# A change to a kernel

A Trainium2 kernel in Tile for eight cores. Each change is traced through the code before it is run; then its result is given, and at the end why.

## The inputs

From the reference program:

~~~python
kernel_name = 'mk_adaln_d1_jaxref_r8_be7687'
~~~

The reference program's inputs, by name, type and shape, before any split over the cores:

~~~text
L0_attn_out: bfloat16 [16, 512, 128]
L0_attn_W_write: bfloat16 [128, 128]
L0_attn_W_read: bfloat16 [128, 128]
L0_attn_decay: bfloat16 [2]
L0_attn_log_alpha: bfloat16 [2]
L0_ffn_router_w: bfloat16 [8, 128]
L0_ffn_w1: bfloat16 [8, 256, 128]
L0_ffn_b1: bfloat16 [8, 256]
L0_ffn_w2: bfloat16 [8, 128, 256]
L0_ffn_b2: bfloat16 [8, 128]
L0_c: bfloat16 [16, 128]
L0_wmod: bfloat16 [128, 768]
~~~

## The kernel

This version passes the check below.

~~~python
import concourse.bass as bass
from concourse import mybir
from concourse.libnrt import PhysicalAddress, logical_to_physical_core_id
from concourse.replica_groups import get_dma_mask_from_physical
ALL = ("core_a", "core_b", "hbm")
BF = mybir.dt.bfloat16
F32 = mybir.dt.float32
ACT = mybir.ActivationFunctionType
ALU = mybir.AluOpType
POOL = mybir.EngineType.Pool
SP = mybir.EngineType.SP
def input_shard_spec():
    return {
        "L0_attn_out": (ALL, None, None),
        "L0_c": (ALL, None),
    }
def _chip(arm):
    base = arm.logical - arm.logical % 8
    phys = [logical_to_physical_core_id(base + r, arm.node_id_4) for r in range(8)]
    return arm.logical % 8, phys
def kernel(tc, ins, outs):
    nc = tc.nc
    out = outs[0]
    x_d = ins["L0_attn_out"]
    groups = [list(range(8))]
    V, A, G_, T = nc.vector, nc.scalar, nc.gpsimd, nc.tensor
    with (
        tc.sbuf_pool(name="const", bufs=1) as cp,
        tc.sbuf_pool(name="work", bufs=2) as wp,
        tc.sbuf_pool(name="hmp", bufs=8) as hp,
        tc.sbuf_pool(name="hsp", bufs=4) as hsp,
        tc.psum_pool(name="acc", bufs=1) as accp,
        tc.psum_pool(name="big", bufs=2) as pp,
        tc.psum_pool(name="mmp", bufs=4) as mp,
        tc.tile_pool(name="dr", bufs=1, space=bass.MemoryType.DRAM) as dp,
    ):
        recv = [dp.tile([7, n, 128], BF, name=f"recv{i}") for i, n in enumerate((512, 256, 256))]
        osb = cp.tile([128, 8, 128], BF, name="osb")
        def ps(name, dt=F32, n=512):
            return pp.tile([128, n], dt, name=name, tag="big")
        def pm(name, dt=F32, n=512):
            return mp.tile([128, n], dt, name=name, tag="mm")
        x = [cp.tile([128, 4, 128], BF, name=f"x{b}") for b in range(2)]
        cst = cp.tile([2, 128], BF, name="cst")
        rwst = cp.tile([8, 128], BF, name="rwst")
        b2st = cp.tile([8, 128], BF, name="b2st")
        b1st = cp.tile([8, 256], BF, name="b1st")
        dec = cp.tile([128, 2], BF, name="dec")
        lal = cp.tile([128, 2], BF, name="lal")
        wmod = cp.tile([128, 768], BF, name="wmod")
        wwr = cp.tile([128, 128], BF, name="wwr")
        wrd = cp.tile([128, 128], BF, name="wrd")
        w1n = cp.tile([128, 8, 2, 128], BF, name="w1n")
        w2n = cp.tile([128, 8, 256], BF, name="w2n")
        w1v = ins["L0_ffn_w1"][:, :, :].rearrange("e (p c) d -> p e c d", c=2)
        w2v = ins["L0_ffn_w2"][:, :, :].rearrange("e h f -> h e f")
        sched = tc.manual_schedule()
        sched.__enter__()
        A.dma_start(out=dec[:], in_=ins["L0_attn_decay"][:].partition_broadcast(128))
        A.dma_start(out=wrd[:], in_=ins["L0_attn_W_read"][:, :])
        A.preload_act_table_set("natural_log_exp_and_others")
        for j in (0, 2):
            nc.sync.dma_start(out=x[0][:, j : j + 2, :], in_=x_d[0, 128 * j : 128 * j + 256, :].rearrange("(j p) d -> p j d", p=128))
        nc.sync.dma_start(out=wmod[:], in_=ins["L0_wmod"][:, :])
        nc.sync.dma_start(out=wwr[:], in_=ins["L0_attn_W_write"][:, :])
        nc.sync.dma_start(out=x[1][:], in_=x_d[1, :, :].rearrange("(j p) d -> p j d", p=128))
        for q in range(2):
            nc.sync.dma_start(out=w1n[:, 4 * q : 4 * q + 4, :, :], in_=w1v[:, 4 * q : 4 * q + 4, :, :])
        for q in range(2):
            nc.sync.dma_start(out=w2n[:, 4 * q : 4 * q + 4, :], in_=w2v[:, 4 * q : 4 * q + 4, :])
        zt = cp.tile([128, 512], BF, name="zt")
        V.memset(zt[:], 0.0)
        ident = cp.tile([128, 128], BF, name="ident")
        V.memset(ident[:], 1.0)
        epsc = cp.tile([128, 1], F32, name="epsc")
        V.memset(epsc[:], 1e-5)
        mhalf = cp.tile([128, 4], F32, name="mhalf")
        V.memset(mhalf[:], -0.5)
        hT = cp.tile([128, 2, 514], BF, name="hT")
        V.memset(hT[:, :, 0:2], 0.0)
        wrT = cp.tile([128, 2, 128], BF, name="wrT")
        V.memset(wrT[:], 0.0)
        ones = cp.tile([128, 128], BF, name="ones")
        V.memset(ones[:], 1.0)
        G_.dma_start(out=cst[:], in_=ins["L0_c"][:, :])
        G_.dma_start(out=lal[:], in_=ins["L0_attn_log_alpha"][:].partition_broadcast(128))
        G_.affine_select(out=ident[:], in_=ident[:], compare_op=ALU.is_equal, fill=0.0, base=0,
                         pattern=[[-1, 128]], channel_multiplier=1)
        diff = cp.tile([128, 128], F32, name="diff")
        G_.iota(diff[:], pattern=[[1, 128]], base=-1, channel_multiplier=-1, allow_small_or_imprecise_dtypes=True)
        kcol = cp.tile([128, 1], F32, name="kcol")
        G_.iota(kcol[:], pattern=[[0, 1]], base=127, channel_multiplier=-1, allow_small_or_imprecise_dtypes=True)
        ramp = cp.tile([128, 384], F32, name="ramp")
        G_.iota(ramp[:], pattern=[[1, 384]], base=0, channel_multiplier=0, allow_small_or_imprecise_dtypes=True)
        with tc.collective(replica_groups=groups, shared_outs=[t[:] for t in recv], sems=3) as cc:
            def warm(k, n=512):
                t = pm("warm")
                for _ in range(k):
                    T.matmul(t[:, 0:n], lhsT=zt[:, 0:128], rhs=zt[:, 0:n], start=True, stop=True)
            nmr = [cp.tile([128, 4], F32, name=f"nmr{b}") for b in range(2)]
            def norm_a(b, src, js):
                for j in js:
                    A.activation(xn[0][b][:, j, :], src[:, j, :], ACT.Identity, scale=rs[0][b][:, j : j + 1], bias=nmr[b][:, j : j + 1])
            def nmr_v(b):
                V.scalar_tensor_tensor(out=nmr[b][:], in0=mv[0][b][:, :, 0], scalar=-1.0, in1=rs[0][b][:], op0=ALU.mult, op1=ALU.mult)
            warm(5)
            st = [[cp.tile([128, 4, 6], F32, name=f"st{k}{b}") for b in range(2)] for k in range(2)]
            mv = [[cp.tile([128, 4, 2], F32, name=f"mv{k}{b}") for b in range(2)] for k in range(2)]
            rs = [[cp.tile([128, 4], F32, name=f"rs{k}{b}") for b in range(2)] for k in range(2)]
            xn = [[cp.tile([128, 4, 128], BF, name=f"xn{k}{b}") for b in range(2)] for k in range(2)]
            def bn(k, b, src, js=range(4)):
                for j in js:
                    V.bn_stats(out=st[k][b][:, j, :], in_=src[:, j, :])
            def aggr(k, b):
                for j in range(4):
                    V.bn_aggr(out=mv[k][b][:, j, :], in_=st[k][b][:, j, :])
            def rstd_ln(k, b):
                A.activation(rs[k][b][:], mv[k][b][:, :, 1], ACT.Ln, bias=epsc[:])
            def rstd_exp(k, b):
                A.activation(rs[k][b][:], rs[k][b][:], ACT.Exp, scale=-0.5)
            def rstd_pool(k, b):
                V.tensor_scalar(out=rs[k][b][:], in0=mv[k][b][:, :, 1], scalar1=1e-5, scalar2=None, op0=ALU.add)
                G_.tensor_tensor(out=rs[k][b][:], in0=rs[k][b][:], in1=mhalf[:], op=ALU.pow)
            def norm(k, b, src, js=range(4), eng=V):
                for j in js:
                    eng.tensor_scalar(out=xn[k][b][:, j, :], in0=src[:, j, :], scalar1=mv[k][b][:, j, 0:1],
                                      scalar2=rs[k][b][:, j : j + 1], op0=ALU.subtract, op1=ALU.mult)
            def trans(k, b):
                tp = ps("tp", BF)
                for j in range(4):
                    T.transpose(tp[:, 128 * j : 128 * j + 128], xn[k][b][:, j, :], ident[:])
                return tp
            edec = cp.tile([128, 2], F32, name="edec")
            nlg = cp.tile([128, 2], F32, name="nlg")
            lg = cp.tile([128, 2], F32, name="lg")
            lgc = cp.tile([128, 1], F32, name="lgc")
            cT = cp.tile([128, 2], F32, name="cT")
            sg = cp.tile([128, 2], F32, name="sg")
            sf = cp.tile([128, 2], F32, name="sf")
            sc = cp.tile([128, 2, 2], BF, name="sc")
            mod = cp.tile([128, 6, 2], F32, name="mod")
            opc = cp.tile([128, 6, 2], F32, name="opc")
            sgn = cp.tile([128, 6, 2], F32, name="sgn")
            clp = cp.tile([128, 6, 2], F32, name="clp")
            gat = cp.tile([128, 6, 2], F32, name="gat")
            al = cp.tile([128, 2], F32, name="al")
            M = cp.tile([128, 2, 128], F32, name="M")
            gp = cp.tile([128, 2], F32, name="gp")
            G = cp.tile([128, 3, 128], BF, name="G")
            dga = cp.tile([128, 2, 128], BF, name="dga")
            dgb = cp.tile([128, 2, 128], BF, name="dgb")
            A0 = cp.tile([128, 2, 128], BF, name="A0")
            Wc = cp.tile([128, 2, 2, 128], BF, name="Wc")
            rwT = cp.tile([128, 8], BF, name="rwT")
            b1T = cp.tile([128, 2, 8], F32, name="b1T")
            gbrow = cp.tile([128, 2, 128], F32, name="gbrow")
            W1T = cp.tile([128, 16, 128], BF, name="W1T")
            W2T = cp.tile([128, 16, 128], BF, name="W2T")
            CB = cp.tile([128, 8, 1024], BF, name="CB")
            h2T = cp.tile([128, 1024], BF, name="h2T")
            x1 = [accp.tile([128, 4, 128], F32, name=f"x1_{b}") for b in range(2)]
            x1s = cp.tile([128, 8, 128], F32, name="x1s")
            def evac(eng, o, i):
                if eng is A:
                    A.copy(o, i)
                else:
                    V.tensor_copy(out=o, in_=i)
            def ln1_out(b, tp):
                if b:
                    V.tensor_scalar(out=hT[:, b, 2:514], in0=tp[:], scalar1=opc[:, 1, b : b + 1], scalar2=mod[:, 0, b : b + 1],
                                    op0=ALU.mult, op1=ALU.add)
                    return
                A.activation(hT[:, b, 2:514], tp[:], ACT.Identity, scale=opc[:, 1, b : b + 1], bias=mod[:, 0, b : b + 1])
            def w_src(which, i):
                return w1n[:, i // 2, i % 2, :] if which == 1 else w2n[:, i // 2, i % 2 :: 2]
            def w_T(which, q, t):
                for i in range(8):
                    T.transpose(t[:, 128 * i : 128 * i + 128], w_src(which, 8 * q + i), ident[:])
            def w_ev(which, q, t, eng, half=None):
                dst = (W1T if which == 1 else W2T)[:, 8 * q : 8 * q + 8, :].rearrange("p a b -> p (a b)")
                sl = slice(0, 1024) if half is None else slice(512 * half, 512 * half + 512)
                evac(eng, dst[:, sl], t[:, sl])
            def build_small(alloc, eng):
                sp = alloc("st2", BF, 32)
                T.transpose(sp[:, 0:8], rwst[:], ident[0:8, 0:8])
                for c in range(2):
                    T.transpose(sp[:, 8 + 8 * c : 16 + 8 * c], b1st[:, c::2], ident[0:8, 0:8])
                evac(eng, rwT[:], sp[:, 0:8])
                evac(eng, b1T[:], sp[:, 8:24].rearrange("p (c k) -> p c k", c=2))
            def build_dgb():
                for b in range(2):
                    V.tensor_scalar(out=dgb[:, b, :], in0=ident[:], scalar1=gat[:, 5, b : b + 1], scalar2=None, op0=ALU.mult)
            gbt = {}
            def gbrow_m():
                gbt[0] = ps("gbp")
                T.matmul(gbt[0][:, 0:256], lhsT=ones[:], rhs=dgb[:].rearrange("p a b -> p (a b)"), start=True, stop=True)
            def gbrow_e():
                V.tensor_copy(out=gbrow[:].rearrange("p a b -> p (a b)"), in_=gbt[0][:, 0:256])
            def H(b, n, sh=0):
                return hT[:, b, 2 - sh + 128 * n : 130 - sh + 128 * n]
            hTg, wkg, vv, SM, Pm = {}, {}, {}, {}, {}
            def a_hTg(b, es=range(3)):
                for e in es:
                    t = wp.tile([128, 3 - e, 128], BF, name=f"hTg{e}")
                    G_.tensor_tensor(out=t[:], in0=hT[:, b, 2 + 128 * (e + 1) : 514].rearrange("p (n c) -> p n c", c=128),
                                     in1=G[:, e : e + 1, :].to_broadcast([128, 3 - e, 128]), op=ALU.mult)
                    hTg[b, e] = t
            wkt, ppt = {}, {}
            def a_wc(b, eng):
                evac(eng, Wc[:, b, :, :].rearrange("p h o -> p (h o)"), wct[b])
            wct = {}
            def a_wkm(b):
                wkt[b] = ps("wkp", F32, 384)
                for n in range(3):
                    T.matmul(wkt[b][:, 128 * n : 128 * n + 128], lhsT=H(b, n, 1), rhs=ident[:], start=(n == 0), stop=(n == 2))
            def a_wke(b):
                wkg[b] = wp.tile([128, 3, 2, 64], BF, name="wkg")
                V.tensor_tensor(out=wkg[b][:], in0=wkt[b][:].rearrange("p (n h d) -> p n h d", n=3, h=2),
                                in1=gp[:].unsqueeze(1).unsqueeze(3).to_broadcast([128, 3, 2, 64]), op=ALU.mult)
            vpt = {}
            def a_vm(b, q):
                if q == 0:
                    vv[b] = wp.tile([128, 4, 2, 128], BF, name="vv")
                vpt[b, q] = pm("vps")
                for n in range(2):
                    T.matmul(vpt[b, q][:, 256 * n : 256 * n + 256], lhsT=H(b, 2 * q + n),
                             rhs=Wc[:, b, :, :].rearrange("p h o -> p (h o)"), start=(n == 0), stop=(n == 1))
            def a_ve(b, eng, q):
                evac(eng, vv[b][:, 2 * q : 2 * q + 2, :, :].rearrange("p a h o -> p (a h o)"), vpt[b, q][:])
            spt = {}
            def a_sm(b):
                SM[b] = wp.tile([128, 2, 4, 128], BF, name="SM")
                spt[b] = [pm("sps")[:] for h in range(2)]
                for h in range(2):
                    a_sm1(b, h)
            def a_sm1(b, h):
                if b:
                    if h == 0:
                        SM[b] = wp.tile([128, 2, 4, 128], BF, name="SM")
                        spt[b] = {}
                    spt[b][h] = ps("sps")[:]
                sl = slice(64 * h, 64 * h + 64)
                for n in range(4):
                    T.matmul(spt[b][h][:, 128 * n : 128 * n + 128], lhsT=H(b, n, 1)[sl], rhs=H(b, n)[sl],
                             start=(n == 0), stop=(n == 3))
            def a_se(b):
                for h in range(2):
                    a_se1(b, h)
            def a_se1(b, h):
                    V.tensor_tensor(out=SM[b][:, h, :, :], in0=spt[b][h].rearrange("p (n c) -> p n c", n=4),
                                    in1=M[:, h : h + 1, :].to_broadcast([128, 4, 128]), op=ALU.mult)
            def a_pm(b):
                Pp = ppt[b] = ps("Pp", F32, 384)
                for n in range(3):
                    for h in range(2):
                        sl = slice(64 * h, 64 * h + 64)
                        T.matmul(Pp[sl, 128 * n : 128 * n + 128], lhsT=wkg[b][:, n, h, :], rhs=vv[b][:, n, h, :],
                                 start=(n == 0), stop=(n == 2))
            def a_pe(b, eng):
                Pm[b] = wp.tile([128, 3, 128], BF, name="Pm")
                evac(eng, Pm[b][:].rearrange("p a b -> p (a b)"), ppt[b][:])
            def a_x1a(b):
                X = x1[b]
                T.matmul(X[:].rearrange("p a b -> p (a b)"), lhsT=ident[:], rhs=x[b][:].rearrange("p a b -> p (a b)"),
                         start=True, stop=False)
                for n in range(4):
                    T.matmul(X[:, n, :], lhsT=H(b, n), rhs=dga[:, b, :], start=False, stop=False)
            def a_x1b(b):
                for h in range(2):
                    for n in range(4):
                        T.matmul(x1[b][:, n, :], lhsT=SM[b][:, h, n, :], rhs=vv[b][:, n, h, :], start=False, stop=False)
            def a_x1c(b):
                for n in range(1, 4):
                    for m in range(n):
                        T.matmul(x1[b][:, n, :], lhsT=hTg[b, n - 1 - m][:, m, :], rhs=Pm[b][:, m, :], start=False,
                                 stop=(n == 3 and m == 2))
            def ln2_out(b, eng, tp):
                o = h2T[:, 512 * b : 512 * b + 512]
                if eng is A:
                    A.activation(o, tp[:], ACT.Identity, scale=opc[:, 4, b : b + 1], bias=mod[:, 3, b : b + 1])
                else:
                    V.tensor_scalar(out=o, in0=tp[:], scalar1=opc[:, 4, b : b + 1], scalar2=mod[:, 3, b : b + 1],
                                    op0=ALU.mult, op1=ALU.add)
            rt = {}
            lpt, upt = {}, {}
            def r_lm(b):
                lp = lpt[b] = ps("lp", F32, 32)
                for n in range(4):
                    o = 512 * b + 128 * n
                    T.matmul(lp[:, 8 * n : 8 * n + 8], lhsT=h2T[:, o : o + 128], rhs=rwT[:], start=(n == 0), stop=(n == 3))
            def r_top(b):
                lg8 = lpt[b][:].rearrange("p (n e) -> p n e", n=4)
                mx = wp.tile([128, 4, 8], F32, name="mx")
                for n in range(4):
                    V.max(out=mx[:, n, :], in_=lg8[:, n, :])
                ms = wp.tile([128, 4, 1], F32, name="ms")
                V.tensor_tensor(out=ms[:], in0=mx[:, :, 0:1], in1=mx[:, :, 1:2], op=ALU.add)
                mk = wp.tile([128, 4, 8], F32, name="mk")
                V.tensor_tensor(out=mk[:], in0=lg8, in1=mx[:, :, 1:2].to_broadcast([128, 4, 8]), op=ALU.is_ge)
                z = wp.tile([128, 4, 8], F32, name="z")
                V.scalar_tensor_tensor(out=z[:], in0=ms[:].to_broadcast([128, 4, 8]), scalar=-0.5, in1=lg8,
                                       op0=ALU.mult, op1=ALU.add)
                th = wp.tile([128, 4, 8], F32, name="th")
                rt[b] = th, mk, z, wp.tile([128, 4, 8], BF, name="u")
            def r_tanh(b):
                th, mk, z, u = rt[b]
                A.activation(th[:], z[:], ACT.Tanh)
            uT = [cp.tile([8, 512], BF, name=f"uT{b}") for b in range(2)]
            def r_u(b):
                th, mk, z, u = rt[b]
                V.scalar_tensor_tensor(out=u[:], in0=th[:], scalar=1.0, in1=mk[:], op0=ALU.add, op1=ALU.mult)
            def r_up(b):
                u = rt[b][3]
                up = upt[b] = ps("up")
                for n in range(4):
                    T.matmul(up[0:8, 128 * n : 128 * n + 128], lhsT=u[:, n, :], rhs=ident[:], start=(n == 0), stop=(n == 3))
            def r_ut(b):
                V.tensor_copy(out=uT[b][:], in_=upt[b][0:8, :])
                for e in range(8):
                    nc.sync.dma_start(out=CB[:, e, 512 * b : 512 * b + 512], in_=uT[b][e : e + 1, :].unsqueeze(1).to_broadcast([1, 128, 512]))
            def y_b2(b):
                for n in range(4):
                    T.matmul(x1[b][:, n, :], lhsT=uT[b][:, 128 * n : 128 * n + 128], rhs=b2st[:], start=(n == 0), stop=False,
                             skip_group_check=True)
            units = [(e, 0, 512) for e in range(8)] + [(e, 512, 512) for e in range(7)] + [(7, 512, 256), (7, 768, 256)]
            steps = []
            for k, (e, t0, tn) in enumerate(units):
                steps += [(k, c, 0, tn) for c in range(2)]
            mt, hmt, hst = {}, {}, {}
            def mm1(s):
                k, c, o0, n = steps[s]
                e, t0, tn = units[k]
                mt[s] = pm("mm")
                if 9 <= s < 9:
                    T.matmul(mt[s][:, 0:256], lhsT=zt[:, 0:128], rhs=zt[:, 0:256], start=True, stop=True)
                for o in range(0, n, 512):
                    w = min(512, n - o)
                    T.matmul(mt[s][:, o : o + w], lhsT=W1T[:, 2 * e + c, :], rhs=h2T[:, t0 + o0 + o : t0 + o0 + o + w],
                             start=True, stop=True)
            def gelu(s):
                k, c, o0, n = steps[s]
                e, t0, tn = units[k]
                if k not in hmt:
                    hmt[k] = hp.tile([128, 2, 512], BF, name="hmid")
                A.activation(hmt[k][:, c, o0 : o0 + n], mt.pop(s)[:, 0:n], ACT.Gelu, bias=b1T[:, c, e : e + 1])
            def gate(k, eng=V, cs=(0, 2), ts=None):
                e, t0, tn = units[k]
                if k not in hst:
                    hst[k] = hsp.tile([128, 2, 512], BF, name="hs")
                a, z = cs
                i, j = ts or (0, tn)
                eng.tensor_tensor(out=hst[k][:, a:z, i:j], in0=hmt[k][:, a:z, i:j],
                                  in1=CB[:, e : e + 1, t0 + i : t0 + j].to_broadcast([128, z - a, j - i]), op=ALU.mult)
            def mm2(k, cs=(0, 1), blks=None):
                e, t0, tn = units[k]
                for c in cs:
                    for blk in blks or range(t0 // 128, (t0 + tn) // 128):
                        o = 128 * blk - t0
                        T.matmul(x1[blk // 4][:, blk % 4, :], lhsT=hst[k][:, c, o : o + 128], rhs=W2T[:, 2 * e + c, :],
                                 start=False, stop=False, skip_group_check=True)
            def finish_rows(b, n0, n1):
                n = n1 - n0
                t = wp.tile([128, 4, 128], F32, name="yt")
                V.tensor_tensor(out=t[:, 0:n, :], in0=x1[b][:, n0:n1, :], in1=gbrow[:, b : b + 1, :].to_broadcast([128, n, 128]),
                                op=ALU.mult)
                V.tensor_tensor(out=osb[:, 4 * b + n0 : 4 * b + n1, :], in0=t[:, 0:n, :], in1=x1s[:, 4 * b + n0 : 4 * b + n1, :],
                                op=ALU.add)
            def send(piece, t0, tn):
                b, o0 = divmod(t0, 512)
                tok = "(j p) d -> p j d"
                src = osb[:, t0 // 128 : (t0 + tn) // 128, :]
                for arm in tc.SwitchCoreId([POOL, SP], n=512):
                    r, phys = _chip(arm)
                    if r == 0:
                        cc.wait_entry_barrier(synchronizes=[recv[piece][:]])
                        total = sum(get_dma_mask_from_physical(phys[k], phys[0]).bit_count() for k in range(1, 8))
                        cc.wait_inc(cc.sems[piece], total, acquire=[recv[piece][:]])
                        nc.sync.dma_start(out=out[2 + b :: 2, o0 : o0 + tn, :], in_=recv[piece][:])
                    else:
                        dst = PhysicalAddress.from_phys(phys[0])
                        cc.remote_dma(recv[piece][r - 1, :, :].rearrange(tok, p=128), src, remote_sem=cc.sems[piece],
                                      pid=dst.pnc, routing_id=dst.rid,
                                      dma_engine_mask=get_dma_mask_from_physical(phys[r], phys[0]))
            wx = x1[1][:].rearrange("p a b -> p (a b)").bitcast(BF)
            A.activation(edec[:], dec[:], ACT.Exp, scale=-1.0)
            stp = ps("stp", BF, 128)
            T.transpose(stp[:, 0:2], cst[:], ident[0:2, 0:2])
            bn(0, 0, x[0], (0, 1))
            V.tensor_copy(out=cT[:], in_=stp[:, 0:2])
            A.activation(sg[:], cT[:], ACT.Exp, scale=-1.0)
            A.activation(nlg[:], edec[:], ACT.Ln, bias=1.0)
            A.activation(sg[:], sg[:], ACT.Ln, bias=1.0)
            bn(0, 0, x[0], (2, 3))
            G_.tensor_scalar(out=lg[:], in0=nlg[:], scalar1=-1.0, scalar2=None, op0=ALU.mult)
            for h in range(2):
                sl = slice(64 * h, 64 * h + 64)
                G_.tensor_scalar(out=lgc[sl, :], in0=nlg[sl, h : h + 1], scalar1=-1.0, scalar2=None, op0=ALU.mult)
            A.activation(al[:], lal[:], ACT.Exp)
            A.activation(sg[:], sg[:], ACT.Exp, scale=-1.0)
            G_.dma_start(out=rwst[:], in_=ins["L0_ffn_router_w"][:, :])
            G_.dma_start(out=b1st[:], in_=ins["L0_ffn_b1"][:, :])
            G_.dma_start(out=b2st[:], in_=ins["L0_ffn_b2"][:, :])
            aggr(0, 0)
            A.activation(gp[:, 0:1], kcol[:], ACT.Exp, scale=lg[:, 0:1])
            rstd_ln(0, 0)
            A.activation(gp[:, 1:2], kcol[:], ACT.Exp, scale=lg[:, 1:2])
            rstd_exp(0, 0)
            warm(1)
            wrp = ps("wrp", BF, 128)
            T.transpose(wrp[:], wrd[:], ident[:])
            V.tensor_tensor(out=sc[:, 0, :], in0=cT[:], in1=sg[:], op=ALU.mult)
            V.tensor_tensor(out=sf[:], in0=cT[:], in1=sg[:], op=ALU.mult)
            V.tensor_scalar(out=wrT[0:64, 0, :], in0=wrp[0:64, :], scalar1=al[0:64, 0:1], scalar2=None, op0=ALU.mult)
            V.tensor_tensor(out=sc[:, 1, :], in0=sf[:], in1=sc[:, 0, :], op=ALU.subtract)
            V.tensor_scalar(out=wrT[64:128, 1, :], in0=wrp[64:128, :], scalar1=al[64:128, 1:2], scalar2=None, op0=ALU.mult)
            nmr_v(0)
            warm(4, 256)
            mps = ps("mps", F32, 24)
            for i in range(6):
                T.matmul(mps[:, 4 * i : 4 * i + 4], lhsT=wmod[:, 128 * i : 128 * i + 128],
                         rhs=sc[:].rearrange("p a b -> p (a b)"), start=(i == 0), stop=(i == 5))
            a0p = ps("a0p", F32, 256)
            for h in range(2):
                T.matmul(a0p[:, 128 * h : 128 * h + 128], lhsT=wrT[:, h, :], rhs=wwr[:], start=(h == 0), stop=(h == 1))
            warm(2, 256)
            norm_a(0, x[0], (3,))
            norm(0, 0, x[0], (0,))
            V.tensor_reduce(out=mod[:], in_=mps[:].rearrange("p (i s b) -> p i b s", i=6, s=2),
                            axis=mybir.AxisListType.X, op=ALU.add)
            norm(0, 0, x[0], (1, 2))
            V.scalar_tensor_tensor(out=clp[:], in0=mod[:], scalar=-1.0, in1=mod[:], op0=ALU.mult, op1=ALU.max)
            V.tensor_scalar(out=sgn[:], in0=mod[:], scalar1=0.0, scalar2=0.5, op0=ALU.is_ge, op1=ALU.subtract)
            V.tensor_scalar(out=opc[:], in0=mod[:], scalar1=1.0, scalar2=None, op0=ALU.add)
            V.scalar_tensor_tensor(out=gat[:], in0=clp[:], scalar=0.25, in1=sgn[:], op0=ALU.max, op1=ALU.mult)
            A.activation(G[:].rearrange("p a b -> p (a b)"), ramp[:], ACT.Exp, scale=lgc[:])
            A.copy(A0[:].rearrange("p h d -> p (h d)"), a0p[:])
            tp0 = trans(0, 0)
            for b in range(2):
                V.tensor_scalar(out=dga[:, b, :], in0=ident[:], scalar1=gat[:, 2, b : b + 1], scalar2=2.0,
                                op0=ALU.mult, op1=ALU.mult)
            def decay_mask(h):
                A.activation(M[:, h, :], diff[:], ACT.Exp, scale=lg[:, h : h + 1])
                G_.affine_select(out=M[:, h, :], in_=M[:, h, :], compare_op=ALU.is_gt, fill=0.0, base=0,
                                 pattern=[[1, 128]], channel_multiplier=-1)
            ln1_out(0, tp0)
            w_T(1, 0, wx)
            for b in range(2):
                wct[b] = pm("wcp")[:, 0:256] if b == 0 else ps("wcp", F32, 256)[:]
                for h in range(2):
                    T.matmul(wct[b][:, 128 * h : 128 * h + 128], lhsT=A0[:, h, :], rhs=dga[:, b, :],
                             start=(h == 0), stop=(h == 1))
            a_hTg(0, (2,))
            decay_mask(0)
            decay_mask(1)
            a_hTg(0, (0, 1))
            a_wc(0, V)
            a_wc(1, A)
            bn(0, 1, x[1], (0,))
            a_wkm(0)
            a_sm(0)
            a_vm(0, 0)
            a_vm(0, 1)
            a_x1a(0)
            a_wke(0)
            a_se(0)
            a_ve(0, A, 0)
            a_ve(0, A, 1)
            w_ev(1, 0, wx, A, 0)
            a_pm(0)
            a_x1b(0)
            a_pe(0, A)
            w_ev(1, 0, wx, A, 1)
            bn(0, 1, x[1], (1, 2, 3))
            aggr(0, 1)
            rstd_ln(0, 1)
            rstd_exp(0, 1)
            a_x1c(0)
            bn(1, 0, x1[0], (0, 1))
            nmr_v(1)
            bn(1, 0, x1[0], (2, 3))
            w1q = pm("w1q", BF, 1024)
            w_T(1, 1, w1q)
            w_T(2, 0, wx)
            aggr(1, 0)
            norm_a(1, x[1], (0,))
            rstd_ln(1, 0)
            rstd_exp(1, 0)
            norm_a(1, x[1], (1, 2))
            A.preload_act_table_set("gelu_and_others")
            norm(0, 1, x[1], (3,))
            w_ev(1, 1, w1q, V, 0)
            build_small(ps, V)
            warm(4)
            tp1 = trans(0, 1)
            norm(1, 0, x1[0])
            w_ev(1, 1, w1q, V, 1)
            tp2 = trans(1, 0)
            ln2_out(0, V, tp2)
            ln1_out(1, tp1)
            a_hTg(1)
            mm1(0)
            r_lm(0)
            a_vm(1, 0)
            mm1(1)
            a_vm(1, 1)
            a_wkm(1)
            mm1(2)
            a_sm1(1, 0)
            a_sm1(1, 1)
            def x1s_ev(b):
                A.copy(x1s[:, 4 * b : 4 * b + 4, :].rearrange("p a b -> p (a b)"), x1[b][:].rearrange("p a b -> p (a b)"))
            def w2q_T():
                ev["w2q"] = ps("w2q", BF, 1024)
                w_T(2, 1, ev["w2q"])
            def own(k):
                A.dma_start(out=out[k // 2, 256 * (k % 2) : 256 * (k % 2) + 256, :].rearrange("(j p) d -> p j d", p=128),
                            in_=osb[:, 2 * k : 2 * k + 2, :])
            def d(f, *a):
                return lambda: f(*a)
            def finish(k):
                piece, b, n0, n1, t0, tn = fin[k]
                finish_rows(b, n0, n1)
                send(piece, t0, tn)
            ev = {
                0: [d(r_top, 0), d(a_wke, 1), d(a_se1, 1, 0), d(a_ve, 1, A, 0)],
                1: [d(r_tanh, 0), d(r_u, 0), lambda: w_ev(2, 0, wx, V), d(a_ve, 1, A, 1), d(r_up, 0), d(r_ut, 0), d(a_pm, 1), d(a_x1a, 1)],
                2: [d(a_pe, 1, V), d(a_se1, 1, 1), d(build_dgb)],
                3: [d(a_x1b, 1)],
                4: [d(a_x1c, 1), d(bn, 1, 1, x1[1]), d(aggr, 1, 1), d(rstd_pool, 1, 1)],
                6: [d(w2q_T), d(gate, 0)],
                7: [lambda: w_ev(2, 1, ev["w2q"], V), d(gate, 1), d(gbrow_m)],
                8: [d(x1s_ev, 1), d(norm, 1, 1, x1s[:, 4:8, :]), d(gbrow_e), d(gate, 2, G_)],
                9: [d(x1s_ev, 0)],
                10: [lambda: ln2_out(1, V, trans(1, 1)), d(y_b2, 0), d(mm2, 0), d(gate, 3)],
                11: [d(r_lm, 1), d(r_top, 1), d(mm2, 1)],
                12: [d(gate, 4), d(mm2, 3), d(gate, 5, G_)],
                13: [d(r_tanh, 1), d(r_u, 1), d(gate, 6)],
                14: [d(r_up, 1), d(r_ut, 1), d(mm2, 4)],
                15: [d(mm2, 2), d(gate, 7)],
                16: [d(mm2, 6)],
                17: [d(mm2, 5)],
                18: [d(mm2, 7), d(y_b2, 1), d(finish, 0)],
                19: [d(gate, 8)],
                20: [d(mm2, 8, (0,)), d(gate, 9)],
                21: [d(mm2, 8, (1,))],
                22: [d(gate, 10), d(mm2, 9, (0,))],
                23: [d(mm2, 9, (1,))],
                24: [d(gate, 11), d(mm2, 10, (0,))],
                25: [d(mm2, 10, (1,))],
                26: [d(gate, 12), d(mm2, 11, (0,))],
                27: [d(mm2, 11, (1,))],
                28: [d(gate, 13), d(mm2, 12, (0,))],
                29: [d(gate, 14, V, (0, 1)), d(mm2, 12, (1,))],
                30: [d(gate, 14, V, (1, 2)), d(mm2, 13, (0,))],
                31: [d(gate, 15), d(mm2, 13, (1,)), d(mm2, 14, (0,))],
                32: [d(gate, 16, V, (0, 1)), d(mm2, 14, (1,), (4, 5)), d(mm2, 15)],
            }
            fin = {0: (0, 0, 0, 4, 0, 512), 1: (1, 1, 0, 2, 512, 256), 2: (2, 1, 2, 4, 768, 256)}
            LA = 3
            for s in range(len(steps)):
                gelu(s)
                if s + LA < len(steps):
                    mm1(s + LA)
                for f in ev.get(s, ()):
                    f()
            gate(16, V, (1, 2))
            mm2(14, (1,), (6, 7))
            mm2(16)
            finish_rows(1, 0, 2)
            send(*fin[1][0::4], fin[1][5])
            finish_rows(1, 2, 4)
            send(*fin[2][0::4], fin[2][5])
            for k in range(4):
                own(k)
            sched.__exit__(None, None, None)
~~~

## The check

Each version is built for the chip and then run in the instruction-level simulator with its race detector on. The run must end, and the outputs must be finite and agree with the reference within bounds. A version can fail by a data race, a semaphore race, a deadlock, NaN or inf, wrong values, a read of memory that it has not written, or a refusal by the build. The simulator fills memory that was never written with NaN and refuses most reads of bytes that still belong to an earlier tile. Tile gives a tile its slot at its first write; tiles of one tag take their slots in the order in which the code first writes them, while other ready work may be reordered; a deadlock over slots is found when the kernel is built.

## Change 1, to the kernel above

~~~diff
--- before.py
+++ after.py
@@ -250,7 +250,7 @@
                     V.tensor_tensor(out=SM[b][:, h, :, :], in0=spt[b][h].rearrange("p (n c) -> p n c", n=4),
                                     in1=M[:, h : h + 1, :].to_broadcast([128, 4, 128]), op=ALU.mult)
             def a_pm(b):
-                Pp = ppt[b] = ps("Pp", F32, 384)
+                Pp = ppt[b] = (pm if b else ps)("Pp", F32, 384)
                 for n in range(3):
                     for h in range(2):
                         sl = slice(64 * h, 64 * h + 64)
@@ -487,6 +487,7 @@
             rstd_exp(1, 0)
             norm_a(1, x[1], (1, 2))
             A.preload_act_table_set("gelu_and_others")
+            w_ev(2, 0, wx, A)
             norm(0, 1, x[1], (3,))
             w_ev(1, 1, w1q, V, 0)
             build_small(ps, V)
@@ -501,9 +502,9 @@
             mm1(0)
             r_lm(0)
             a_vm(1, 0)
+            a_wkm(1)
             mm1(1)
             a_vm(1, 1)
-            a_wkm(1)
             mm1(2)
             a_sm1(1, 0)
             a_sm1(1, 1)
@@ -523,37 +524,39 @@
                 send(piece, t0, tn)
             ev = {
                 0: [d(r_top, 0), d(a_wke, 1), d(a_se1, 1, 0), d(a_ve, 1, A, 0)],
-                1: [d(r_tanh, 0), d(r_u, 0), lambda: w_ev(2, 0, wx, V), d(a_ve, 1, A, 1), d(r_up, 0), d(r_ut, 0), d(a_pm, 1), d(a_x1a, 1)],
-                2: [d(a_pe, 1, V), d(a_se1, 1, 1), d(build_dgb)],
-                3: [d(a_x1b, 1)],
-                4: [d(a_x1c, 1), d(bn, 1, 1, x1[1]), d(aggr, 1, 1), d(rstd_pool, 1, 1)],
-                6: [d(w2q_T), d(gate, 0)],
-                7: [lambda: w_ev(2, 1, ev["w2q"], V), d(gate, 1), d(gbrow_m)],
-                8: [d(x1s_ev, 1), d(norm, 1, 1, x1s[:, 4:8, :]), d(gbrow_e), d(gate, 2, G_)],
-                9: [d(x1s_ev, 0)],
-                10: [lambda: ln2_out(1, V, trans(1, 1)), d(y_b2, 0), d(mm2, 0), d(gate, 3)],
-                11: [d(r_lm, 1), d(r_top, 1), d(mm2, 1)],
-                12: [d(gate, 4), d(mm2, 3), d(gate, 5, G_)],
-                13: [d(r_tanh, 1), d(r_u, 1), d(gate, 6)],
-                14: [d(r_up, 1), d(r_ut, 1), d(mm2, 4)],
-                15: [d(mm2, 2), d(gate, 7)],
-                16: [d(mm2, 6)],
+                1: [d(r_tanh, 0), d(r_u, 0), d(a_ve, 1, A, 1), d(a_se1, 1, 1), d(a_pm, 1), d(r_up, 0),
+                    d(a_pe, 1, V), d(r_ut, 0), d(a_x1a, 1)],
+                2: [d(a_x1b, 1)],
+                3: [d(a_x1c, 1), d(bn, 1, 1, x1[1]), d(aggr, 1, 1), d(rstd_pool, 1, 1)],
+                4: [d(w2q_T), d(build_dgb)],
+                5: [lambda: w_ev(2, 1, ev["w2q"], V)],
+                6: [d(x1s_ev, 1), d(gbrow_m)],
+                7: [d(gbrow_e), d(norm, 1, 1, x1s[:, 4:8, :]), d(gate, 0)],
+                8: [d(x1s_ev, 0), d(gate, 2, G_), lambda: ln2_out(1, V, trans(1, 1)), d(gate, 1)],
+                9: [d(y_b2, 0), d(mm2, 0), d(r_lm, 1)],
+                10: [d(r_top, 1)],
+                11: [d(mm2, 1)],
+                12: [d(r_tanh, 1), d(r_u, 1), d(gate, 3), d(gate, 5, G_), d(mm2, 2)],
+                13: [d(r_up, 1), d(r_ut, 1)],
+                14: [d(mm2, 3), d(gate, 4)],
+                15: [d(mm2, 4), d(gate, 6)],
+                16: [d(mm2, 6), d(gate, 7)],
                 17: [d(mm2, 5)],
-                18: [d(mm2, 7), d(y_b2, 1), d(finish, 0)],
-                19: [d(gate, 8)],
-                20: [d(mm2, 8, (0,)), d(gate, 9)],
-                21: [d(mm2, 8, (1,))],
-                22: [d(gate, 10), d(mm2, 9, (0,))],
-                23: [d(mm2, 9, (1,))],
-                24: [d(gate, 11), d(mm2, 10, (0,))],
-                25: [d(mm2, 10, (1,))],
-                26: [d(gate, 12), d(mm2, 11, (0,))],
-                27: [d(mm2, 11, (1,))],
-                28: [d(gate, 13), d(mm2, 12, (0,))],
-                29: [d(gate, 14, V, (0, 1)), d(mm2, 12, (1,))],
-                30: [d(gate, 14, V, (1, 2)), d(mm2, 13, (0,))],
-                31: [d(gate, 15), d(mm2, 13, (1,)), d(mm2, 14, (0,))],
-                32: [d(gate, 16, V, (0, 1)), d(mm2, 14, (1,), (4, 5)), d(mm2, 15)],
+                18: [d(mm2, 7)],
+                19: [d(gate, 8), d(y_b2, 1)],
+                20: [d(finish_rows, 0, 0, 2), d(gate, 9), d(mm2, 8, (0,))],
+                21: [d(finish_rows, 0, 2, 4), lambda: send(0, 0, 512), d(mm2, 8, (1,)), d(gate, 10)],
+                22: [d(mm2, 9, (0,))],
+                23: [d(mm2, 9, (1,)), d(gate, 11)],
+                24: [d(mm2, 10, (0,))],
+                25: [d(mm2, 10, (1,)), d(mm2, 11, (0,))],
+                26: [d(mm2, 11, (1,)), d(gate, 12)],
+                27: [d(mm2, 12, (0,))],
+                28: [d(mm2, 12, (1,)), d(gate, 13)],
+                29: [d(mm2, 13, (0,))],
+                30: [d(mm2, 13, (1,)), d(gate, 14)],
+                31: [d(mm2, 14, (0,)), d(gate, 15)],
+                32: [d(mm2, 14, (1,)), d(mm2, 15), d(gate, 16, V, (0, 1))],
             }
             fin = {0: (0, 0, 0, 4, 0, 512), 1: (1, 1, 0, 2, 512, 256), 2: (2, 1, 2, 4, 768, 256)}
             LA = 3
@@ -564,7 +567,6 @@
                 for f in ev.get(s, ()):
                     f()
             gate(16, V, (1, 2))
-            mm2(14, (1,), (6, 7))
             mm2(16)
             finish_rows(1, 0, 2)
             send(*fin[1][0::4], fin[1][5])
~~~

### Trace

1. The diff, hunk by hunk.
 - `a_pm`: for b=1, `Pp` ([128,384] F32) moves from tag "big" (2 slots) to tag "mm" (4 slots).
 - Prologue: `w_ev(2, 0, wx, A)` is added after the gelu table preload. It reads `wx` (the bank of `x1[1]`) and writes `W2T[:, 0:8]` from ACT.
 - `a_wkm(1)` moves ahead of `mm1(1)`; tag "big".
 - `ev`: events move among steps. The DVE copy of `wx` leaves, `build_dgb` goes to 4, `w2q` to 4/5, the layer-norm-2 chain to 3..8, and `finish(0)` becomes two `finish_rows` calls and a send. The gates and `mm2` calls are redistributed.
 - Tail: `mm2(14, (1,), (6, 7))` is removed.

2. `wx` aliasing. Is `x1[1]` overwritten before ACT has copied the transposes? `wx` is a bitcast of `x1[1][:]`, 512 fp32 = 1024 bf16 columns. `w_T(2, 0, wx)` comes after both `w_ev(1, 0, wx, A, ...)` halves, and the new copy comes after that `w_T`. The next write is `a_x1a(1)` in `ev[1]`, with `start=True` over all 512 columns, later in code on the same tile, so Tile orders it behind the copy. `W2T[:, 0:8]` is first read by `mm2(0)` at step 9. The copy is legal: ACT reads PSUM as bf16 and writes SBUF. The Trainium skill's ScalarE page puts copy in every table set, so the preloaded gelu set holds it. Closed.

3. Does that ACT copy stall on PE work that itself needs later ACT work? `w_T(2, 0, wx)` follows `a_x1c(0)` and `w_T(1, 1, w1q)` on PE. `w1q` takes an "mm" slot freed by `a_se(0)` or `a_ve(0, A, ...)`, all earlier. `a_x1c(0)` needs `Pm[0]`, from an earlier ACT copy. No edge points forward.

4. "mm" slots, now with `Pp`. First-write order: mm0, v10, mm1, v11, mm2, mm3, mm4, Pp, mm5, mm6.
 - The first four fill the slots. mm2 takes mm0's after `gelu(0)`, and mm3 takes v10's after `a_ve(1, A, 0)`.
 - mm4 takes mm1's after `gelu(1)`, and Pp takes v11's after `a_ve(1, A, 1)`.
 - mm5 to mm8 take the slots of mm2, mm3, mm4 and Pp, freed by `gelu(2)`, `gelu(3)`, `gelu(4)` and `a_pe(1, V)`, in whatever order these come free.

 ACT's order is gelu0, a_ve10, gelu1, r_tanh0, a_ve11, gelu2. gelu1 needs mm1 and a_ve11 needs v11, both on PE ahead of mm2. r_tanh0 needs `r_top(0)`, which needs only lp, also ahead. No cycle.

5. "big" slots: lp, wkp, sps10, sps11, up, w2q, gbp, tp, lp1, up1. lp and wkp follow tp1/tp2, released by `ln2_out(0, V, tp2)` and `ln1_out(1, tp1)` on DVE. sps10 waits for `r_top(0)`, sps11 for `a_wke(1)`, up for `a_se1(1,0)`, w2q for `a_se1(1,1)`, gbp for `r_ut(0)`, tp for the `w2q` copy at step 5, lp1 for `gbrow_e`, and up1 for `ln2_out(1)`. Every release is written before the tile that needs it, except the first two sps waits. Those reach only the DVE head of `ev[0]`, whose inputs lp and wkp precede them on PE.

6. Step 1 in detail: can DVE hang at `a_pe(1, V)` ahead of `r_ut(0)`? PE runs Pp's six matmuls, then up's four. Pp needs `wkg[1]` (step 0) and `vv[1]` n=0..2, whose second half is `a_ve(1, A, 1)`, written before `a_pm`. DVE's earlier items are `r_u(0)` and `a_se1(1,1)`; sps11 precedes mm3 on PE. up needs `u`, from `r_u(0)`. It drains. Pp writes all 384 columns on both 64-partition halves, each half's first matmul with start; `a_pe` reads exactly those.

7. `a_x1a(1)`, `a_x1b(1)`, `a_x1c(1)` at steps 1, 2, 3: `SM[1]` has both heads by step 1, `vv[1]` both halves, `Pm[1]` by `a_pe`, and `hTg[1]` from the prologue. `bn`, `aggr` and `rstd_pool` follow the closing matmul. `x1s_ev(1)` at 6 precedes `norm` at 7, and `trans(1, 1)` follows at 8. `h2T[:, 512:]` is written at 8; its first readers are `r_lm(1)` at 9 and mm1(16), issued at s=13.

8. Does `y_b2` erase a residual still needed? `y_b2(0)` at 9 starts `x1[0]`'s bank after `x1s_ev(0)` at 8. `y_b2(1)` at 19 follows `x1s_ev(1)` and `bn`, and precedes `mm2(8)` at 20. Only n=0 has start: by the Trainium skill's PSUM page it clears the bank's bits, so n=1..3 overwrite, and later matmuls add. Units 0..7 touch only `x1[0]`.

9. Gates need both gelus: unit k ends at step 2k+1. Gate 0 is at 7, 2 at 8, 1 at 8, 3 and 5 at 12 (5 needs 11), 4 at 14, 6 at 15 (13), 7 at 16 (15), 8 at 19 (17), 9 at 20 (19), 10 at 21 (21, after `gelu(21)`), 11 at 23, 12 at 26, 13 at 28, 14 at 30, 15 at 31 (31). Gate 16's c=0 is at 32, when step 32 has just made c=0; c=1 comes after the loop. Every `mm2(k)` follows its gate: 2 at 12, 5 at 17, 14 at 31/32.

10. `hs`, four slots, first-write order 0,2,1,3,5,4,6,7,8. Tile 5 (step 12) needs one release: `mm2(0)` at 9. Tile 4 (step 14) has `mm2(1)` and `mm2(2)` at 11 and 12. Tile 6 uses the third of those and 7 uses `mm2(3)` at 14. At 21, tile 10 finds 6, 5 and 7 released by 18. At 30, tile 14 finds 12 finished at 28; at 32, tile 16 finds 13 finished at 30. `hmid`, eight slots: unit 8's first gelu at 16 needs gate 0 at 7, and unit 11 at 22 needs gate 3 at 12. No deadlock.

11. Removed tail call: is c=1 of unit 14 lost for blocks 6 and 7? Unit 14 is (6,512,512), and `mm2(14, (1,))` with `blks=None` covers `range(4, 8)`. The removed blocks are now in step 32, once each. Unit 15 covers 4 and 5; unit 16 covers 6 and 7.

12. Output: `finish_rows(0,0,2)` at 20 and `(0,2,4)` at 21 follow all eight units (the last is `mm2(7)` at 18) and `gbrow_e` at 7. `send(0, 0, 512)` follows both row pairs, with the arguments `finish` used. `yt` reads only `0:n`, the part written. POOL has no gate after step 12, so core 0's wait there blocks no compute. `dgb` at 4 precedes `gbrow_m` at 6.

13. Weighing: the riskiest new access is the `Pp` tile sharing tag "mm" with the pipelined expert matmuls. It closes because `a_ve(1, A, 1)` is written before `a_pm(1)` and depends on nothing behind it. The early `wx` copy closes on the same-tile order before `a_x1a(1)`. No fault was found, so the forecast is that the check will be met; the residual doubt lies in the many reordered slots.

Verdict before the run: it passes the check (chance of passing: 88 in 100).

### Result

The version passed the check.

## Why change 1 passed

A near version read memory that it had not written, or went out of bounds:

~~~text
concourse.bass_interp.WorkerFailure: Worker process crashed during simulation: 1 (exit code 1), 2 (exit code 1), 3 (exit code 1), 4 (exit code 1), 5 (exit code 1), 6 (exit code 1), 7 (exit code 1), 8 (exit code 1)
Worker 1 raised RuntimeError: Attempt to read data for sbuf tensor hmid_1461 (id: 129) accessed memory that's potentially conflicting with
- hmid_607 (line 344, id: 102)
(The other workers' errors are in this exception's `raised`, and on stderr.)
~~~

From that version to this one:

~~~diff
--- before.py
+++ after.py
@@ -547,6 +547,6 @@
                 20: [d(finish_rows, 0, 0, 2), d(gate, 9), d(mm2, 8, (0,))],
                 21: [d(finish_rows, 0, 2, 4), lambda: send(0, 0, 512), d(mm2, 8, (1,)), d(gate, 10)],
-                22: [d(mm2, 9, (0,)), d(gate, 11)],
-                23: [d(mm2, 9, (1,))],
+                22: [d(mm2, 9, (0,))],
+                23: [d(mm2, 9, (1,)), d(gate, 11)],
                 24: [d(mm2, 10, (0,))],
                 25: [d(mm2, 10, (1,)), d(mm2, 11, (0,))],
~~~

The change moves gates 10 and 11 one step earlier, each onto the step of its second gelu. Unit k below 17 gets its two `hmid` halves from `gelu(2*k)` and `gelu(2*k + 1)`, and `gate(k)` with its default `cs=(0, 2)` reads both. The loop calls `gelu(s)` before the events of step s, so the earliest legal step for a whole gate is 2k+1. The new table uses that limit at `gate, 10` in step 21, `gate, 11` in step 23 and `gate, 15` in step 31. Before the change `gate, 11` stood at 24.

The line that holds is `23: [d(mm2, 9, (1,)), d(gate, 11)]`. The near version had `gate, 11` at step 22, after `gelu(22)` had written only c=0. The gate was then traced ahead of the c=1 write, so no dependency could make it wait. It read the half of the slot still carrying an earlier tile, which is what the message says of `hmid_1461` against `hmid_607`. With eight `hmid` slots the earlier holder is likely unit 3's tile. The rule, that most reads of bytes still belonging to an earlier tile are refused, comes from the check and the message; the step limit comes from the code.

On a chip. No chip run of this version is shown, and a pass in the simulator leaves that open.

The trace in hindsight. The forecast was right. Step 9 decided it: "unit k ends at step 2k+1", with "11 at 23" equal to 2·11+1. Step 10 gives the slot history: unit 11 starts at 22 in a slot last needed by `gate(3)` at 12, which fits the stale tile in the message. Of step 12's "core 0's wait there", `cc.wait_inc` by default executes nothing and holds no engine; that `cc.wait_entry_barrier` blocks no compute rests on POOL having no gate after step 12. Step 13 ranked the `Pp` tile as riskiest, while the near run failed at a gate that step 9 had tested. The pass settles the slot doubts of steps 4, 5, 6 and 10: a deadlock over slots is found when the kernel is built.

To carry over. When a change moves consumers in a step table that is unrolled in code order, compare each consumer's step with the step of the last write among all the halves it reads, and check whether the producer runs before or after the events of its own step.
